# A change to a kernel

A Trainium2 kernel in raw Bass. Each change is traced through the code before it is run; then its result is given, and at the end why.

## The inputs

From the reference program:

~~~python
kernel_name = 'mk_recurrent_d2_jaxref_r8_05c400'
~~~

The reference program's inputs, by name, type and shape:

~~~text
L0_attn_X: float32 [4, 1024, 128]
L0_attn_W_qkv: float32 [128, 3072]
L0_attn_W_out: float32 [1024, 128]
L0_ffn_router_w: float32 [8, 128]
L0_ffn_w_fc: float32 [8, 512, 128]
L0_ffn_w_proj: float32 [8, 128, 512]
L0_ffn_shared_fc: float32 [512, 128]
L0_ffn_shared_proj: float32 [128, 512]
L1_attn_dt: float32 [64]
L1_attn_A: float32 [64]
L1_attn_Bmat: float32 [128, 64]
L1_attn_C: float32 [64, 128]
L1_attn_D: float32 [128]
L1_attn_norm_w: float32 [128]
L1_ffn_w_gate: float32 [352, 128]
L1_ffn_w_up: float32 [352, 128]
L1_ffn_w_down: float32 [128, 352]
~~~

## The kernel

This version passes the check below. Parts that the changes do not touch are left out, as marked.

~~~python
import concourse.bass as bass
from concourse import mybir
from contextlib import ExitStack
F32 = mybir.dt.float32
F32R = mybir.dt.float32r
U32 = mybir.dt.uint32
ALU = mybir.AluOpType
ACT = mybir.ActivationFunctionType
AX = mybir.AxisListType
B, T, D = 4, 1024, 128
NT = B * T
P = 128
TILES = NT // P
TPB = T // P
CH = 512
NCH = NT // CH
H, DH = 16, 64
PAIRS = H // 2
RING = 8
ADD0 = 8
E, FF = 8, 512
ROUTED = 2 * NT // CH + E - 1
ROW = D + 1
FT = FF // P
S = 64
INNER = 352
# ... lines 27 to 30 left out
def attention_early(nc, ctx, g):
    sb, pb, sem = g.scope(ctx)
    g.qkv = sb("qkv_raw", [P, PAIRS, 3, 2 * DH], F32)
    g.wout = sb("wout_raw", [P, PAIRS, D], F32)
    g.w_hi = sb("w_hi", [P, 2, 2 * DH], F32R)
    g.w_lo = sb("w_lo", [P, 2, 2 * DH], F32R)
# ... lines 37 to 55 left out
def layer0_norm_and_router(nc, ctx, g):
    sb, pb, sem = g.scope(ctx)
# ... lines 58 to 76 left out
    before = sb("before", [P, P], F32)
# ... lines 78 to 96 left out
    x_in = [sem(f"x_in{b}") for b in range(B)]
# ... lines 98 to 104 left out
    xt_ready = sem("xt_ready")
    hi_done = sem("hi_done")
    lo_done = sem("lo_done")
# ... lines 108 to 115 left out
    def tiles(b):
        return slice(b * TPB, (b + 1) * TPB)
    def cols(b):
        return slice(b * T, (b + 1) * T)
    with nc.Block() as block:
        @block.sync
        def _(sp):
# ... lines 123 to 133 left out
            rows, blank_rows = (t.rearrange("(k p n) d -> k p (n d)", k=4, p=P) for t in (g.rows, g.inp["blank_d"]))
# ... lines 135 to 138 left out
        def _(pool):
# ... lines 140 to 155 left out
            pool.sem_inc(g.add_done, ADD0 - 1)
# ... lines 157 to 160 left out
        def _(act):
            for b in range(B):
                act.wait_ge(xt_ready, b + 1)
                nc.scalar.activation(g.xh[:, cols(b)], ps_t[b % 2][:, :], ACT.Copy).then_inc(hi_done, 1)
# ... lines 165 to 168 left out
            nc.scalar.activation(g.w_hi[:, :, :], g.qkv[:, 0, 0:2, :], ACT.Copy).then_inc(g.w_staged, 1)
            act.wait_ge(gap_done, B)
            nc.scalar.activation(ratio[:, :], gap[:, :], ACT.Exp).then_inc(ratio_done, 1)
        @block.vector
        def _(v):
# ... lines 174 to 179 left out
            def moments(b):
                v.wait_ge(x_in[b], 16)
# ... lines 182 to 189 left out
                nc.vector.tensor_scalar(var_eps[:, b, :], mv[:, b, :, 1], LN_EPS, None, ALU.add).then_inc(var_done, 1)
# ... lines 191 to 196 left out
            def low(b):
                v.wait_ge(hi_done, b + 1)
                nc.vector.tensor_tensor(g.xl[:, cols(b)], ps_t[b % 2][:, :], g.xh[:, cols(b)].bitcast(F32), ALU.subtract).then_inc(lo_done, 1)
            def two_largest(b):
# ... lines 201 to 209 left out
                nc.vector.tensor_tensor(gap[:, r], top[:, r, 1], top[:, r, 0], ALU.subtract).then_inc(gap_done, 1)
# ... lines 211 to 217 left out
                nc.vector.tensor_tensor(picks[:, r, :], pick[0][:, r, :], pick[1][:, r, :], ALU.add).then_inc(picks_done, 1)
# ... lines 219 to 222 left out
            nc.vector.tensor_tensor(rw_lo[:, :], rw_raw[:, :], rw_hi[:, :].bitcast(F32), ALU.subtract).then_inc(rw_done, 1)
# ... lines 224 to 269 left out
        def _(pe):
            def transposed(b):
                pe.wait_ge(xn_done, b + 1)
                if b >= 2:
                    pe.wait_ge(lo_done, b - 1)
                for t in range(TPB):
                    ins = nc.tensor.transpose(ps_t[b % 2][:, t * P:(t + 1) * P], x_tok[:, b * TPB + t, :], g.ident[:, :])
                ins.then_inc(xt_ready, 1)
            def router(b):
                pe.wait_ge(lo_done, b + 1)
                if b >= 2:
                    pe.wait_ge(lg_done, b - 1)
                for t in range(TPB):
                    tok = slice(b * T + t * P, b * T + (t + 1) * P)
                    out = ps_lg[b % 2][:, t * E:(t + 1) * E]
                    nc.tensor.matmul(out, g.xh[:, tok], rw_hi[:, :], start=True, stop=False)
                    nc.tensor.matmul(out, g.xh[:, tok], rw_lo[:, :], start=False, stop=False)
                    ins = nc.tensor.matmul(out, g.xl[:, tok], rw_hi[:, :], start=False, stop=True)
                ins.then_inc(lg_ready, 1)
            pe.wait_ge(consts_in, 7 * 16)
            pe.wait_ge(rw_done, 2)
            transposed(0)
            transposed(1)
            router(0)
            transposed(2)
            router(1)
            transposed(3)
            router(2)
            router(3)
            pe.wait_ge(picks_done, B)
            pe.wait_ge(mh_done, 2)
# ... lines 301 to 506 stand in the diff
                nc.scalar.activation(r[:, q % NZ, :], ps_z[q % NZ][:, :], ACT.Relu).then_inc(relu_done, 1)
            def high(i, q):
                act.wait_ge(sq_done, NZ + i * NB + q + 1)
# ... lines 510 to 654 stand in the diff
    KT = T // P
    STEPS = 2 * KT
    VISITS = STEPS // 2
    SCALE = DH ** -0.5
    QW = 2 * FF * E // N
    QUARTERS = 2 * FF // QW
    EARLY = 3
    PARTS = 4
    ADDS = KT - 1
    P0 = 2
    PRESETS = 6
    HEADS = [slice(x * DH, (x + 1) * DH) for x in range(2)]
    qkv, wout, w_hi, w_lo, wv_hi, wv_lo, wo = g.qkv, g.wout, g.w_hi, g.w_lo, g.wv_hi, g.wv_lo, g.wo
    probs, psum_k, mask, ones, ones_r, mxw, V = g.probs, g.psum_k, g.mask, g.ones, g.ones_r, g.mxw, g.V
    w_in, preset, w_staged, wlo_staged, add_done = g.attn_w_in, g.preset, g.w_staged, g.wlo_staged, g.add_done
    k_hi, k_lo, q_hi, q_lo = ([sb(f"{name}{p}", [P, T], F32R) for p in range(2)] for name in ("k_hi", "k_lo", "q_hi", "q_lo"))
    shift = [sb(f"shift{h}", [P, CH], F32R) for h in range(2)]
    V_next = sb("V_next", [P, TPB, 4 * DH], F32)
    xs_hi = sb("xs_hi", [P, T], F32R)
    xs_lo = sb("xs_lo", [P, T], F32R)
# ... lines 675 to 681 left out
    we = sb("we_raw", [P, QW], F32)
# ... lines 683 to 688 left out
    ps_x = pb("ps_x", [P, CH])
# ... lines 690 to 698 left out
    hi_done = sem("qk_hi_done")
# ... lines 700 to 716 left out
    LAST = ["out0", "den1", "out1"]
# ... lines 718 to 720 left out
    READ = {"a": xa_done, "v": xv_done}
# ... lines 722 to 744 left out
    def chunk(name):
# ... lines 746 to 750 left out
    with nc.Block() as block:
        @block.sync
        def _(sp):
            def move(p):
                sp.dma_start(V[p][:, :, :], V_next[:, :, p * 2 * DH:(p + 1) * 2 * DH]).then_inc(v_moved[p], 16)
            def expert_part(n):
                rows, col = bass.ds(n // QUARTERS * P, P), n % QUARTERS * QW
                sp.wait_ge(we_lo_done, n + 1)
                sp.dma_start(g.w_split[rows, bass.ds(col, QW)], we_hi[:, :].bitcast(F32)).then_inc(we_out, 16)
                sp.dma_start(g.w_split[rows, bass.ds(col + 2 * FF, QW)], we_lo[:, :].bitcast(F32)).then_inc(we_out, 16)
            def load_part(n):
                sp.dma_start(we[:, :], g.inp["experts_d"][bass.ds(n // QUARTERS * P, P), bass.ds(n % QUARTERS * QW, QW)]).then_inc(we_in, 16)
# ... lines 763 to 765 left out
            with sp.Fori(0, N // 2) as i:
# ... lines 767 to 770 left out
                sp.dma_start(xs_hi[:, :].bitcast(F32), g.xh[:, batch].bitcast(F32)).then_inc(xs_in, 16)
                sp.dma_start(xs_lo[:, :].bitcast(F32), g.xl[:, batch].bitcast(F32)).then_inc(xs_in, 16)
# ... lines 773 to 782 left out
        def _(pe):
            def bank_free(n, name):
                names = FIRST if n is None else LAST if n is N else LIST
                at = names.index(name)
# ... lines 787 to 791 left out
            def projection(n, name, b):
                bank_free(n, name)
                if name == "K0":
                    pe.wait_ge(w_staged, 1 if n is None else n + 2)
                    pe.wait_ge(wlo_staged, 1 if n is None else n + 2)
                c = "QKV".index(name[0])
                tok = bass.ds(b * T + int(name[1]) * CH, CH)
# ... lines 799 to 801 left out
            def v_rows(n, name, par):
                bank_free(n, name)
                two = int(name[1]) + (par * 2 if n is not None else 0)
                if n is None:
                    hi, lo, w = g.xh, g.xl, slice(0, 2)
                else:
                    hi, lo, w = xs_hi, xs_lo, bass.ds((n // 2 + 1) % (PAIRS // 2) * 2, 2)
                    if two == 0:
                        pe.wait_ge(xs_in, n // 2 * 32 + 32)
                for t in range(2):
                    tok = slice((two * 2 + t) * P, (two * 2 + t + 1) * P)
# ... lines 813 to 895 left out
            for n, par in pairs(pe):
                b = (n + 1) // PAIRS % B
                for t in range(STEPS):
                    p = t // 2
                    unit, i = maximum(t)
                    other = 1 - par if unit > 1 else par
# ... lines 902 to 936 left out
        def _(act):
            def stage(n, par):
# ... lines 939 to 942 left out
            def read(n, name, par):
# ... lines 944 to 948 left out
                elif name[0] == "V":
                    two = int(name[1]) + (0 if n is None else 2 - 2 * par)
                    rows = V_next[:, two * 2:two * 2 + 2, :].rearrange("p t d -> p (t d)")
# ... lines 952 to 1041 left out
            def low(n, name, par):
                hi, lo = (k_hi, k_lo) if name[0] == "K" else (q_hi, q_lo)
                v.wait_ge(hi_done, rounded(n, name))
                nc.vector.tensor_tensor(lo[par][:, chunk(name)], ps_x[:, :], hi[par][:, chunk(name)].bitcast(F32), ALU.subtract).then_inc(xv_done, 1)
# ... lines 1046 to 1154 left out
def layer1(nc, ctx, g):
    sb, pb, sem = g.scope(ctx)
# ... lines 1157 to 1160 left out
    HALF = T // CH
    LAST = NCH - 1
# ... lines 1163 to 1201 left out
    up = sb("up", [P, 2, INNER], F32)
# ... lines 1203 to 1212 left out
    ps_x = ps_a[:, 0:CH]
# ... lines 1214 to 1216 left out
    ps_o = ps_d[:, 0:CH]
    x_in = [sem(f"x1_in{b}") for b in range(B)]
    c_in = sem("l1_consts_in")
    w_in = sem("l1_weights_in")
# ... lines 1221 to 1234 left out
    y_ready = sem("y_ready")
    y_done = sem("y_done")
# ... lines 1237 to 1257 left out
    o_done = sem("o_done")
    stored = sem("stored")
    def rows(b):
        return slice(b * TPB, (b + 1) * TPB)
    def blocks(ap):
        return ap.rearrange("p (n k) -> p n k", k=BLK)
# ... lines 1264 to 1288 left out
    with nc.Block() as block:
# ... lines 1290 to 1354 left out
            def body(c):
                n = streams_before(c)
                if not first(c):
                    pool.wait_ge(hT_ready, c)
                for i, end in enumerate((A_END, 2 * QS if no_input(c) else B_END)):
                    pool.wait_ge(q_step, steps_before(c) + end)
                    scaled(hq[:, i * HT:(i + 1) * HT, :].rearrange("p t (n k) -> p (t n) k", k=BLK), q_h[i],
                           n + i).then_inc(hq_done, 1)
                    if i == 0 and not last(c):
                        hidden(c + 1, 0)
                        hidden(c + 1, 1)
                if not no_input(c):
                    quantised_input(c + 3, steps_before(c) + X_END, n + 2)
            chunks(body)(pool)
        @block.scalar
        def _(act):
# ... lines 1371 to 1374 left out
            def weights():
                act.wait_ge(wT_ready, 1)
                for k in range(2):
                    nc.scalar.activation(wT_gu[:, k * INNER:(k + 1) * INNER], ps_c[:, k * CH:k * CH + INNER], ACT.Copy)
                for j, (lo, n) in enumerate(IB):
                    ins = nc.scalar.activation(wT_dn[0:n, j, :], ps_d[0:n, j * P:(j + 1) * P], ACT.Copy)
                ins.then_inc(wT_done, 1)
# ... lines 1382 to 1404 left out
            def gate(c):
                act.wait_ge(dn_ready, c + 1)
                if not first(c):
                    act.wait_ge(pr2_done, c)
                nc.scalar.activation(g1[:, :], ps_x, ACT.Silu).then_inc(g1_done, 1)
# ... lines 1410 to 1435 left out
            def body(c):
                if not first(c):
                    gate(c - 1)
                if not no_hidden(c):
                    input_T(c + 2)
                if first(c):
                    recurrence(0)
                if not no_result(c):
                    finish(c - 2)
                act.wait_ge(hT_ready, c + 1)
                for j, (lo, n) in enumerate(IB):
                    ins = nc.scalar.activation(hqT[0:n, j, :], ps_h[j][0:n, :], ACT.Copy)
                ins.then_inc(hT_done, 1)
                if not no_hidden(c):
                    gate_up(c + 2)
                if first(c):
                    recurrence(1)
# ... lines 1453 to 1457 left out
        def _(v):
# ... lines 1459 to 1476 left out
            def moments(b):
# ... lines 1478 to 1482 left out
                gate = g.gate[:, b * T:(b + 1) * T]
# ... lines 1484 to 1528 left out
            def body(c):
                hA, hB = ((h[:, bass.ds(c % 2, 1), i * HT:(i + 1) * HT, :].rearrange("p a t (n k) -> p (a t n) k", k=BLK),
                           *(a[:] for a in q_h[i])) for i in range(2))
                v.wait_ge(h_done, c * TC + HT)
                if not first(c):
                    v.wait_ge(hq_done, 2 * c - 1)
                quantise(nc, v, q_step, steps_before(c), [hA])
                if not no_result(c):
                    gated(c - 2)
                v.wait_ge(h_done, c * TC + TC)
                if not first(c):
                    v.wait_ge(hq_done, 2 * c)
                if no_input(c):
                    quantise(nc, v, q_step, steps_before(c) + QS, [hB])
                else:
                    v.wait_ge(xq_done, c + 3)
                    quantise(nc, v, q_step, steps_before(c) + QS, [hB, (input_rows(c + 3), *(a[:] for a in q_x))])
                if first(c):
                    states_of(1)
# ... lines 1548 to 1560 left out
        def _(pe):
            def attended(b):
                if b >= 2:
                    pe.wait_ge(x1_done, b - 1)
                for t in range(TPB):
                    tok = slice(b * T + t * P, b * T + (t + 1) * P)
                    ins = nc.tensor.transpose((ps_a, ps_b)[b % 2][:, t * P:(t + 1) * P], g.sT[:, tok], g.ident[:, :])
                ins.then_inc(prT_ready, 1)
            def weights():
                pe.wait_ge(wq_done, 2)
                pe.wait_ge(ud_done, 1)
                for k in range(2):
                    for j, (lo, n) in enumerate(IB):
                        nc.tensor.transpose(ps_c[:, k * CH + lo:k * CH + lo + n], wq_gu[0:n, 3 * k + j, :], g.ident[0:n, 0:n])
                for j, (lo, n) in enumerate(IB):
                    ins = nc.tensor.transpose(ps_d[0:n, j * P:(j + 1) * P], wq_dn[:, lo:lo + n], g.ident[:, :])
                ins.then_inc(wT_ready, 1)
# ... lines 1578 to 1599 left out
            def gate_up(c):
                pe.wait_ge(xqT_done, c + 1)
                for t in range(TC):
                    if not first(c) or t >= 2:
                        pe.wait_ge(sg_done, c * TC + t - 1)
                    tok = slice(t * P, (t + 1) * P)
                    nc.tensor.matmul(ps_gate[t % 2], xqT[:, tok], wT_gu[:, 0:INNER], start=True, stop=True)
                    nc.tensor.matmul(ps_up[t % 2], xqT[:, tok], wT_gu[:, INNER:2 * INNER], start=True, stop=True).then_inc(gu_ready, 1)
            def token_rows(c):
                pe.wait_ge(pr2_done, c + 1)
                for t in range(TC):
                    o = ps_o[:, t * P:(t + 1) * P]
                    nc.tensor.matmul(o, pr2[:, t * P:(t + 1) * P], g.ident[:, :], start=True, stop=False)
                    ins = nc.tensor.matmul(o, g.ident[:, :], x1[:, bass.ds(c * TC + t, 1), :].rearrange("p a d -> p (a d)"), start=False, stop=True)
                ins.then_inc(o_ready, 1)
# ... lines 1615 to 1622 left out
            pe.wait_ge(x1_done, B)
# ... lines 1624 to 1629 left out
            def recurrence(half):
                for c in range(half * NCH // 2, (half + 1) * NCH // 2):
                    q, k = divmod(c, HALF)
                    pe.wait_ge(scan_done, q // 2 + 1)
                    if c >= 2:
                        pe.wait_ge(y_done, c - 1)
                    r = slice(q % 2 * S, (q % 2 + 1) * S)
                    nc.tensor.matmul(ps_h[c % 2], cmat[r, :], states[r, q // 2, k * CH:(k + 1) * CH], start=True, stop=True).then_inc(y_ready, 1)
            def body(c):
                if not first(c):
                    pe.wait_ge(g1_done, c)
                if not no_hidden(c):
                    input_T(c + 2)
                if first(c):
                    pe.wait_ge(ud_done, B)
                    recurrence(0)
                    pe.wait_ge(y_done, NCH // 2)
                elif no_result(c):
                    pe.wait_ge(y_done, NCH)
                else:
                    token_rows(c - 2)
                    pe.wait_ge(o_done, c - 1)
                pe.wait_ge(hq_done, 2 * c + 2)
                for j, (lo, n) in enumerate(IB):
                    for t in range(TC):
                        ins = nc.tensor.transpose(ps_h[j][0:n, t * P:(t + 1) * P], hq[:, t, lo:lo + n], g.ident[:, :])
                ins.then_inc(hT_ready, 1)
                if not no_hidden(c):
                    gate_up(c + 2)
                pe.wait_ge(hT_done, c + 1)
                for j, (lo, n) in enumerate(IB):
                    ins = nc.tensor.matmul(ps_x, wT_dn[0:n, j, :], hqT[0:n, j, :], start=j == 0, stop=j == 2)
                ins.then_inc(dn_ready, 1)
                if first(c):
                    recurrence(1)
            chunks(body)(pe)
            token_rows(LAST - 1)
            pe.wait_ge(o_done, LAST)
            token_rows(LAST)
class Shared:
    def __init__(self, nc):
        self.nc = nc
    def scope(self, ctx):
        nc = self.nc
        def sb(name, shape, dt):
            return ctx.enter_context(nc.sbuf_tensor(name, shape, dt))
        def pb(name, shape):
            return ctx.enter_context(nc.psum_tensor(name, shape, F32))
        def sem(name):
            return ctx.enter_context(nc.semaphore(name))
        return sb, pb, sem
def program(nc, args, out):
    g = Shared(nc)
    g.inp = args
    g.out = out
    g.rows = nc.dram_tensor("rows", (ROUTED * CH, ROW), F32, kind="Internal").ap()
    g.w_split = nc.dram_tensor("w_split", (E * P, 4 * FF), F32, kind="Internal").ap()
    g.results = nc.dram_tensor("results", (2 * NT + ROUTED * CH, D), F32, kind="Internal").ap()
    with ExitStack() as ctx:
        sb, pb, sem = g.scope(ctx)
        g.ident = sb("ident", [P, P], F32)
        g.x_tok = sb("x_tok", [P, NT], F32)
        g.gate = g.x_tok
        g.sT = sb("sT", [P, NT], F32)
        with ExitStack() as layer0:
            sb0, _, _ = g.scope(layer0)
            g.xh = sb0("xh", [P, NT], F32R)
            g.xl = sb0("xl", [P, NT], F32R)
            g.weight = sb0("weight", [P, 2, TILES], F32)
            g.pos = sb0("pos", [P, 2, TILES], U32)
            g.tile_w = sb0("tile_w", [P, ROUTED], U32)
            with ExitStack() as early:
                attention_early(nc, early, g)
                with ExitStack() as stage:
                    layer0_norm_and_router(nc, stage, g)
# ... lines 1705 to 1713 stand in the diff
    c = np.ascontiguousarray
    def both(fc, proj):
        n = fc.shape[0]
        up = fc.transpose(0, 2, 1)
        dn = proj.transpose(0, 2, 1).reshape(n, FT, P, D).transpose(0, 2, 1, 3).reshape(n, P, FF)
        return c(np.concatenate([up, dn], axis=2).reshape(n * P, 2 * FF))
    wq = a["L0_attn_W_qkv"].reshape(D, PAIRS, 2 * DH, 3)
    carry = np.ones((P, E, TILES), np.float32)
    carry[:, :, 0] = 0.0
    blank = np.zeros((ROUTED * CH, ROW), np.uint32)
    blank[:, D] = 2 * NT + np.arange(ROUTED * CH)
    mask = np.zeros((2, DH, 4), np.float32)
    for j in range(4):
        mask[:, j, j] = -1.0
    return {
        "X": c(a["L0_attn_X"]),
        "ident_d": np.eye(P, dtype=np.float32),
        "iota8_d": c(np.broadcast_to(np.arange(E, dtype=np.float32), (P, E))),
        "router_wT": c(a["L0_ffn_router_w"].T),
        "before_d": np.triu(np.ones((P, P), np.float32), 1),
        "carry_d": carry,
        "tile_no_d": c(np.broadcast_to(np.arange(ROUTED, dtype=np.float32), (P, ROUTED))),
# ... lines 1736 to 1759 left out
    for name, value in layouts(np, {k: np.asarray(v) for k, v in inputs.items()}).items():
# ... lines 1761 to 1766 left out
~~~

## The check

Each version is built for the chip and then run in the instruction-level simulator with its race detector on. The run must end, and the outputs must be finite and agree with the reference within bounds. A version can fail by a data race, a semaphore race, a deadlock, NaN or inf, wrong values, a read of memory that it has not written, or a refusal by the build. The simulator fills memory that was never written with NaN and refuses most reads of bytes that still belong to an earlier tile.

## Change 1, to the kernel above

~~~diff
--- before.py
+++ after.py
@@ -301,206 +301,199 @@
             ones_of = picks[:, :, :].rearrange("p t e -> p (t e)")
             nc.tensor.matmul(ps_n[0][:, :], before[:, :], ones_of, start=True, stop=True).then_inc(n_ready, 1)
             nc.tensor.matmul(ps_n[1][:, :], ones[:, :], ones_of, start=True, stop=True).then_inc(n_ready, 1)
-def expert_tiles(nc, ctx, g, routed):
+def expert_tiles(nc, ctx, g):
     sb, pb, sem = g.scope(ctx)
-    tag = "r_" if routed else "s_"
-    NTI = ROUTED if routed else NCH
     NS = 4
-    NI = -(-NTI // NS)
+    NTI = ROUTED + NCH
     NB = NS * FT
-    LAST = NI - 1
-    NTL = NTI - LAST * NS
-    NBL = NTL * FT
+    LOOP = (1, ROUTED // NS)
+    LAST = (NTI - 1) // NS
     LAG = 5
     SPLIT = 2
     NZ = 4
     NH = 8
     NO = 2
-    NW = NS if routed else 1
     NX = 2
-    r = sb(tag + "relu", [P, NZ, CH], F32)
-    r2 = sb(tag + "relu2", [P, NH, CH], F32)
-    h_hi = sb(tag + "h_hi", [P, NH, CH], F32R)
-    h_lo = sb(tag + "h_lo", [P, NH, CH], F32R)
-    if routed:
-        w = [sb(f"{tag}w{s}", [P, 4 * FF], F32R) for s in range(NS)]
-        w_hi = [t[:, 0:2 * FF] for t in w]
-        w_lo = [t[:, 2 * FF:4 * FF] for t in w]
-        w_row = [sb(f"{tag}w_row{s}", [P, 1], U32) for s in range(NS)]
-        x_raw = [sb(f"{tag}x_raw{s}", [P, CH // P, ROW], F32) for s in range(NS)]
-        x_hi = [sb(f"{tag}x_hi{s}", [P, CH], F32R) for s in range(NX)]
-        x_lo = [sb(f"{tag}x_lo{s}", [P, CH], F32R) for s in range(NX)]
-        oT = [sb(f"{tag}oT{s}", [P, CH], F32) for s in range(NO)]
-        y_row = [sb(f"{tag}y_row{s}", [P, CH // P, D], F32) for s in range(NS)]
-        y_at = [sb(f"{tag}y_at{s}", [P, CH // P, 1], U32) for s in range(NS)]
-    else:
-        w_raw = sb("s_w_raw", [P, 2 * FF], F32)
-        w_hi = [sb("s_w_hi", [P, 2 * FF], F32R)]
-        w_lo = [sb("s_w_lo", [P, 2 * FF], F32R)]
-        oT_all = sb("s_oT", [P, NT], F32)
-        y = [sb(f"y{k}", [P, TILES, D], F32) for k in range(2)]
-    ps_z = [pb(f"{tag}ps_z{i}", [P, CH]) for i in range(NZ)]
-    ps_o = [pb(f"{tag}ps_o{i}", [P, CH]) for i in range(NO)]
-    ps_2 = pb(tag + "ps_2", [P, 2 * CH])
-    ps_x, ps_y = ps_2[:, 0:CH], ps_2[:, CH:2 * CH]
-    w_in = [sem(f"{tag}w_in{s}") for s in range(NS if routed else 1)]
-    z_ready = sem(tag + "z_ready")
-    relu_done = sem(tag + "relu_done")
-    sq_done = sem(tag + "sq_done")
-    hi_done = sem(tag + "hi_done")
-    lo_done = sem(tag + "lo_done")
-    down_done = sem(tag + "down_done")
-    o_done = sem(tag + "o_done")
-    y_ready = sem(tag + "y_ready")
-    if routed:
-        x_in = [sem(f"x_in{s}") for s in range(NS)]
-        row_done = sem("row_done")
-        at_done = sem("at_done")
-        places_begun = sem("places_begun")
-        store_begun = sem("store_begun")
-        weights_begun = sem("weights_begun")
-        xt_ready = sem("xt_ready")
-        xhi_done = sem("xhi_done")
-        xlo_done = sem("xlo_done")
-        y_done = sem("y_done")
-        y_out = [sem(f"y_out{s}") for s in range(NS)]
-    else:
-        whi_done = sem("s_whi_done")
-        wlo_done = sem("s_wlo_done")
-        y_in = [[sem(f"y_in{b}{k}") for k in range(2)] for b in range(B)]
-        sum_step = sem("sum_step")
-        sum_done = sem("sum_done")
-        gate_done = sem("gate_done")
-    def is_int(i, value):
-        return isinstance(i, int) and i == value
+    NY = 2
+    r = sb("e_relu", [P, NZ, CH], F32)
+    r2 = sb("e_relu2", [P, NH, CH], F32)
+    h_hi = sb("e_h_hi", [P, NH, CH], F32R)
+    h_lo = sb("e_h_lo", [P, NH, CH], F32R)
+    w = [sb(f"e_ew{s}", [P, 4 * FF], F32R) for s in range(NS)]
+    ws_raw = sb("e_ws_raw", [P, 2 * FF], F32)
+    ws = sb("e_ws", [P, 4 * FF], F32R)
+    x_raw = [sb(f"e_x_raw{s}", [P, CH // P, ROW], F32) for s in range(NS)]
+    x_hi = [sb(f"e_x_hi{s}", [P, CH], F32R) for s in range(NX)]
+    x_lo = [sb(f"e_x_lo{s}", [P, CH], F32R) for s in range(NX)]
+    oT = [sb(f"e_oT{s}", [P, CH], F32) for s in range(NO)]
+    y_row = [sb(f"e_y_row{s}", [P, CH // P, D], F32) for s in range(NS)]
+    y_at = [sb(f"e_y_at{s}", [P, CH // P, 1], U32) for s in range(NS)]
+    y = [[sb(f"e_y{k}{s}", [P, CH // P, D], F32) for k in range(2)] for s in range(NY)]
+    ps_z = [pb(f"e_ps_z{i}", [P, CH]) for i in range(NZ)]
+    ps_o = [pb(f"e_ps_o{i}", [P, CH]) for i in range(NO)]
+    ps_x = pb("e_ps_x", [P, CH])
+    ps_y = pb("e_ps_y", [P, CH])
+    w_in = [sem(f"e_w_in{s}") for s in range(NS)]
+    ws_in = sem("e_ws_in")
+    wshi_done = sem("e_wshi_done")
+    wslo_done = sem("e_wslo_done")
+    x_in = [sem(f"e_x_in{s}") for s in range(NS)]
+    at_done = sem("e_at_done")
+    xt_ready = sem("e_xt_ready")
+    xhi_done = sem("e_xhi_done")
+    xlo_done = sem("e_xlo_done")
+    z_ready = sem("e_z_ready")
+    relu_done = sem("e_relu_done")
+    sq_done = sem("e_sq_done")
+    hi_done = sem("e_hi_done")
+    lo_done = sem("e_lo_done")
+    down_done = sem("e_down_done")
+    o_done = sem("e_o_done")
+    y_ready = sem("e_y_ready")
+    y_done = sem("e_y_done")
+    y_out = [sem(f"e_y_out{s}") for s in range(NS)]
+    store_begun = sem("e_store_begun")
+    y_in = [sem(f"e_y_in{s}") for s in range(NY)]
+    sum_done = sem("e_sum_done")
+    gate_done = sem("e_gate_done")
+    def at(i, s):
+        return i * NS + s
     def near(i, k, n):
-        if k < 0:
-            return None if is_int(i, 0) else (i - 1, k + n)
-        if is_int(i, LAST):
-            return (i, k) if k < n * NTL // NS else None
-        return (i, k) if k < n else (i + 1, k - n)
-    def blocks(i):
-        return range(NBL if is_int(i, LAST) else NB)
+        turn, k = divmod(k, n)
+        j = i + turn if turn else i
+        if isinstance(i, int) and not 0 <= j * n + k < NTI * n // NS:
+            return None
+        return j, k
     def tile(i, s):
         return near(i, s, NS)
     def blk(i, q):
         return near(i, q, NB)
+    def is_routed(i, s):
+        return not isinstance(i, int) or at(i, s) < ROUTED
+    def tiles(i):
+        return [s for s in range(NS) if not isinstance(i, int) or at(i, s) < NTI]
     def turns(eng, body):
         body(0)
-        if LAST > 1:
-            with eng.Fori(1, LAST) as i:
-                body(i)
-        body(LAST)
-    def batch_at(i, s):
-        t = i * NS + s
-        return t // 2 - 2 if t % 2 == 0 and t >= 4 else None
+        with eng.Fori(*LOOP) as i:
+            body(i)
+        for i in range(LOOP[1], LAST + 1):
+            body(i)
+    def tail(lag, n):
+        last = NTI * n // NS
+        return [divmod(k, n) for k in range(last - lag, last)]
+    def on_pool(i, s):
+        return isinstance(i, int) and at(i, s) >= ROUTED + 2
     with nc.Block() as block:
         @block.sync
         def _(sp):
-            if not routed:
-                sp.dma_start(w_raw[:, :], g.inp["shared_d"]).then_inc(w_in[0], 16)
-                for b in range(B):
-                    for k in range(2):
-                        first = k * NT + b * T
-                        sp.dma_start(y[k][:, b * TPB:(b + 1) * TPB, :],
-                                     g.results[first:first + T, :].rearrange("(n p) d -> p n d", p=P)).then_inc(y_in[b][k], 16)
-                return
-            def load(i, s):
-                sp.dma_start(x_raw[s][:, :, :], g.rows[bass.ds((i * NS + s) * CH, CH), :].rearrange("(n p) d -> p n d", p=P)).then_inc(x_in[s], 16)
-            def reload(i, s):
-                sp.wait_ge(xt_ready, (i - 1) * NS + s + 1)
-                sp.wait_ge(at_done, (i - 1) * NS + s + 1)
-                load(i, s)
+            def rows(i, s):
+                if not (isinstance(i, int) and i == 0):
+                    sp.wait_ge(xt_ready, at(i, s) - NS + 1)
+                    sp.wait_ge(at_done, at(i, s) - NS + 1)
+                sp.dma_start(x_raw[s][:, :, :], g.rows[bass.ds(at(i, s) * CH, CH), :].rearrange("(n p) d -> p n d", p=P)).then_inc(x_in[s], 16)
+            def weights(i, s):
+                first = sp.value_load(g.tile_w[0:1, bass.ds(at(i, s), 1)], min_val=0, max_val=(E - 1) * P)
+                if not (isinstance(i, int) and i == 0):
+                    sp.wait_ge(down_done, NH + (at(i, s) - NS + 1) * FT)
+                sp.dma_start(w[s][:, :].bitcast(F32), g.w_split[bass.ds(first, P), :]).then_inc(w_in[s], 16)
+            def sums(v):
+                s = v % NY
+                if v >= NY:
+                    sp.wait_ge(sum_done, v - NY + 1)
+                for k in range(2):
+                    sp.dma_start(y[s][k][:, :, :],
+                                 g.results[k * NT + v * CH:k * NT + (v + 1) * CH, :].rearrange("(n p) d -> p n d", p=P)).then_inc(y_in[s], 16)
+            rows(0, 0)
+            weights(0, 0)
+            rows(0, 1)
+            weights(0, 1)
+            sp.dma_start(ws_raw[:, :], g.inp["shared_d"]).then_inc(ws_in, 16)
+            for s in range(2, NS):
+                rows(0, s)
+                weights(0, s)
+            with sp.Fori(*LOOP) as i:
+                for s in range(NS):
+                    rows(i, s)
+                    weights(i, s)
+            for u in range(LOOP[1] * NS, ROUTED):
+                rows(*divmod(u, NS))
+                weights(*divmod(u, NS))
             for s in range(NS):
-                load(0, s)
-            with sp.Fori(1, LAST) as i:
-                for s in range(NS):
-                    reload(i, s)
-            for s in range(NTL):
-                reload(LAST, s)
+                sp.wait_ge(y_out[s], 64 * len(range(s, ROUTED, NS)))
+            for v in range(NCH):
+                sums(v)
         @block.tensor
         def _(pe):
             def tokens(i, s):
                 pe.wait_ge(x_in[s], i * 16 + 16)
-                if not (is_int(i, 0) and s == 0):
-                    pe.wait_ge(xlo_done, i * NS + s)
+                if not (isinstance(i, int) and at(i, s) == 0):
+                    pe.wait_ge(xlo_done, at(i, s))
                 for t in range(CH // P):
                     ins = nc.tensor.transpose(ps_x[:, t * P:(t + 1) * P], x_raw[s][:, t, 0:D], g.ident[:, :])
                 ins.then_inc(xt_ready, 1)
+            def weights_of(i, s):
+                return w[s] if is_routed(i, s) else ws
             def up(i, q):
                 s, j = divmod(q, FT)
                 if j == 0:
-                    if routed:
-                        pe.wait_ge(xlo_done, i * NS + s + 1)
+                    if is_routed(i, s):
+                        pe.wait_ge(xlo_done, at(i, s) + 1)
                         pe.wait_ge(w_in[s], i * 16 + 16)
-                    elif is_int(i, 0) and s == 0:
-                        pe.wait_ge(wlo_done, 1)
+                    else:
+                        pe.wait_ge(wslo_done, 1)
                 pe.wait_ge(relu_done, i * NB + q + 1)
-                w = slice(j * P, (j + 1) * P)
-                if routed:
+                hi, lo = slice(j * P, (j + 1) * P), slice(2 * FF + j * P, 2 * FF + (j + 1) * P)
+                if is_routed(i, s):
                     xh, xl = x_hi[s % NX][:, :], x_lo[s % NX][:, :]
                 else:
-                    chunk = bass.ds((i * NS + s) * CH, CH)
+                    chunk = slice((at(i, s) - ROUTED) * CH, (at(i, s) - ROUTED + 1) * CH)
                     xh, xl = g.xh[:, chunk], g.xl[:, chunk]
-                wh, wl = w_hi[s % NW], w_lo[s % NW]
+                we = weights_of(i, s)
                 z = ps_z[q % NZ][:, :]
-                nc.tensor.matmul(z, wh[:, w], xh, start=True, stop=False)
-                nc.tensor.matmul(z, wh[:, w], xl, start=False, stop=False)
-                nc.tensor.matmul(z, wl[:, w], xh, start=False, stop=True).then_inc(z_ready, 1)
+                nc.tensor.matmul(z, we[:, hi], xh, start=True, stop=False)
+                nc.tensor.matmul(z, we[:, hi], xl, start=False, stop=False)
+                nc.tensor.matmul(z, we[:, lo], xh, start=False, stop=True).then_inc(z_ready, 1)
             def down(i, q):
                 s, j = divmod(q, FT)
                 if j == 0:
-                    pe.wait_ge(o_done, i * NS + s + 1)
-                pe.wait_ge(lo_done, i * NB + q + 1)
-                w = slice(FF + j * P, FF + (j + 1) * P)
-                wh, wl = w_hi[s % NW], w_lo[s % NW]
+                    pe.wait_ge(o_done, at(i, s) + 1)
+                pe.wait_ge(lo_done, NH + i * NB + q + 1)
+                hi, lo = slice(FF + j * P, FF + (j + 1) * P), slice(3 * FF + j * P, 3 * FF + (j + 1) * P)
+                we = weights_of(i, s)
                 o = ps_o[s % NO][:, :]
-                nc.tensor.matmul(o, wh[:, w], h_hi[:, q % NH, :], start=j == 0, stop=False)
-                nc.tensor.matmul(o, wl[:, w], h_hi[:, q % NH, :], start=False, stop=False)
-                nc.tensor.matmul(o, wh[:, w], h_lo[:, q % NH, :], start=False, stop=j == FT - 1).then_inc(down_done, 1)
+                nc.tensor.matmul(o, we[:, hi], h_hi[:, q % NH, :], start=j == 0, stop=False)
+                nc.tensor.matmul(o, we[:, lo], h_hi[:, q % NH, :], start=False, stop=False)
+                nc.tensor.matmul(o, we[:, hi], h_lo[:, q % NH, :], start=False, stop=j == FT - 1).then_inc(down_done, 1)
             def token_rows(i, s):
-                pe.wait_ge(o_done, NO + i * NS + s + 1)
-                pe.wait_ge(y_done, i * NS + s + 1)
+                pe.wait_ge(o_done, NO + at(i, s) + 1)
+                pe.wait_ge(y_done, at(i, s) + 1)
                 for t in range(CH // P):
                     ins = nc.tensor.transpose(ps_y[:, t * P:(t + 1) * P], oT[s % NO][:, t * P:(t + 1) * P], g.ident[:, :])
                 ins.then_inc(y_ready, 1)
-            def shared_rows(b):
-                pe.wait_ge(o_done, NO + 2 * b + 2)
-                if b:
-                    pe.wait_ge(sum_step, b)
-                for t in range(TPB):
-                    ins = nc.tensor.transpose(ps_2[:, t * P:(t + 1) * P], oT_all[:, b * T + t * P:b * T + (t + 1) * P], g.ident[:, :])
-                ins.then_inc(y_ready, 1)
             def body(i):
-                for q in blocks(i):
-                    s, j = divmod(q, FT)
-                    up(i, q)
-                    if routed and j == 0 and tile(i, s + 1):
-                        tokens(*tile(i, s + 1))
-                    if blk(i, q - LAG):
-                        down(*blk(i, q - LAG))
-                    if routed and j == 0 and tile(i, s - 3):
-                        token_rows(*tile(i, s - 3))
-                    if not routed and j == 0 and batch_at(i, s) is not None:
-                        shared_rows(batch_at(i, s))
+                for s in tiles(i):
+                    for j in range(FT):
+                        q = s * FT + j
+                        up(i, q)
+                        if j == 0 and tile(i, s + 1) and is_routed(*tile(i, s + 1)):
+                            tokens(*tile(i, s + 1))
+                        if blk(i, q - LAG):
+                            down(*blk(i, q - LAG))
+                        if j == 0 and tile(i, s - 3):
+                            token_rows(*tile(i, s - 3))
             pe.sem_inc(down_done, NH)
             pe.sem_inc(y_ready, NO)
-            if routed:
-                tokens(0, 0)
+            tokens(0, 0)
             turns(pe, body)
-            for q in range(NBL - LAG, NBL):
-                down(LAST, q)
-            if routed:
-                for s in range(NTL - 3, NTL):
-                    token_rows(LAST, s)
-                return
-            for b in range(2, B):
-                shared_rows(b)
+            for i, q in tail(LAG, NB):
+                down(i, q)
+            for i, s in tail(3, NS):
+                token_rows(i, s)
         @block.scalar
         def _(act):
             def tokens(i, s):
-                act.wait_ge(xt_ready, i * NS + s + 1)
-                nc.scalar.activation(x_hi[s % NX][:, :], ps_x, ACT.Copy).then_inc(xhi_done, 1)
+                act.wait_ge(xt_ready, at(i, s) + 1)
+                nc.scalar.activation(x_hi[s % NX][:, :], ps_x[:, :], ACT.Copy).then_inc(xhi_done, 1)
             def relu(i, q):
                 act.wait_ge(z_ready, i * NB + q + 1)
                 act.wait_ge(sq_done, i * NB + q + 1)
@@ -510,145 +503,124 @@
                 act.wait_ge(down_done, i * NB + q + 1)
                 nc.scalar.activation(h_hi[:, q % NH, :], r2[:, q % NH, :], ACT.Copy).then_inc(hi_done, 1)
             def result(i, s):
-                act.wait_ge(down_done, NH + (i * NS + s + 1) * FT)
-                if routed:
-                    act.wait_ge(y_ready, i * NS + s + 1)
-                    dst = oT[s % NO][:, :]
-                else:
-                    dst = oT_all[:, bass.ds((i * NS + s) * CH, CH)]
-                nc.scalar.activation(dst, ps_o[s % NO][:, :], ACT.Copy).then_inc(o_done, 1)
+                act.wait_ge(down_done, NH + (at(i, s) + 1) * FT)
+                act.wait_ge(y_ready, at(i, s) + 1)
+                nc.scalar.activation(oT[s % NO][:, :], ps_o[s % NO][:, :], ACT.Copy).then_inc(o_done, 1)
             def token_rows(i, s):
-                act.wait_ge(y_ready, NO + i * NS + s + 1)
-                if not is_int(i, 0):
+                act.wait_ge(y_ready, NO + at(i, s) + 1)
+                if not (isinstance(i, int) and i == 0):
                     act.wait_ge(y_out[s], i * 64)
-                nc.scalar.activation(y_row[s][:, :, :].rearrange("p t d -> p (t d)"), ps_y, ACT.Copy).then_inc(y_done, 1)
-            def gate(b):
-                act.wait_ge(sum_done, b + 1)
-                rows = g.gate[:, b * TPB * D:(b + 1) * TPB * D]
-                nc.scalar.activation(rows, rows, ACT.Silu).then_inc(gate_done, 1)
+                nc.scalar.activation(y_row[s][:, :, :].rearrange("p t d -> p (t d)"), ps_y[:, :], ACT.Copy).then_inc(y_done, 1)
+            def gate(v):
+                act.wait_ge(sum_done, v + 1)
+                part = g.gate[:, v * CH:(v + 1) * CH]
+                nc.scalar.activation(part, part, ACT.Silu).then_inc(gate_done, 1)
             def body(i):
-                for q in blocks(i):
-                    s, j = divmod(q, FT)
-                    relu(i, q)
-                    if blk(i, q - SPLIT):
-                        high(*blk(i, q - SPLIT))
-                    if routed and j == 0 and tile(i, s + 1):
-                        tokens(*tile(i, s + 1))
-                    if routed and j == 1 and tile(i, s - 3):
-                        token_rows(*tile(i, s - 3))
-                    if j == 3 and tile(i, s - 2):
-                        result(*tile(i, s - 2))
+                for s in tiles(i):
+                    for j in range(FT):
+                        q = s * FT + j
+                        relu(i, q)
+                        if blk(i, q - SPLIT):
+                            high(*blk(i, q - SPLIT))
+                        if j == 0 and tile(i, s + 1) and is_routed(*tile(i, s + 1)):
+                            tokens(*tile(i, s + 1))
+                        if j == 1 and tile(i, s - 3) and is_routed(*tile(i, s - 3)):
+                            token_rows(*tile(i, s - 3))
+                        if j == 3 and tile(i, s - 2):
+                            result(*tile(i, s - 2))
             act.sem_inc(relu_done, NZ)
             act.sem_inc(o_done, NO)
-            if routed:
-                act.sem_inc(y_done, 1)
-                tokens(0, 0)
-            else:
-                act.wait_ge(w_in[0], 16)
-                nc.scalar.activation(w_hi[0][:, :], w_raw[:, :], ACT.Copy).then_inc(whi_done, 1)
+            act.sem_inc(y_done, 1)
+            tokens(0, 0)
+            act.wait_ge(ws_in, 16)
+            nc.scalar.activation(ws[:, 0:2 * FF], ws_raw[:, :], ACT.Copy).then_inc(wshi_done, 1)
             turns(act, body)
-            for q in range(NBL - SPLIT, NBL):
-                high(LAST, q)
-            for s in range(NTL - 2, NTL):
-                result(LAST, s)
-            if routed:
-                for s in range(NTL - 3, NTL):
-                    token_rows(LAST, s)
-                return
-            for b in range(B):
-                gate(b)
+            for i, q in tail(SPLIT, NB):
+                high(i, q)
+            for i, s in tail(2, NS):
+                result(i, s)
+            for v in range(NCH):
+                gate(v)
         @block.gpsimd
         def _(pool):
-            if not routed:
-                return
-            def weight_rows(i, s):
-                if not is_int(i, 0):
-                    pool.wait_ge(down_done, NH + ((i - 1) * NS + s + 1) * FT)
-                nc.gpsimd.tensor_copy(w_row[s][:, :], g.tile_w[:, bass.ds(i * NS + s, 1)]).then_inc(row_done, 1)
-            def weights(s):
-                nc.gpsimd.indirect_dma_start(w[s][:, :].bitcast(F32), None, g.w_split[:, :],
-                                             bass.IndirectOffsetOnAxis(ap=w_row[s][:, 0:1], axis=0)).then_inc(w_in[s], 16)
-            def places(i, s):
-                pool.wait_ge(x_in[s], i * 16 + 16)
-                if not is_int(i, 0):
-                    pool.wait_ge(y_out[s], i * 64)
-                pool.sem_inc(places_begun, 1)
-                nc.gpsimd.tensor_copy(y_at[s][:, :, :], x_raw[s][:, :, D:ROW].bitcast(U32)).then_inc(at_done, 1)
             def store(i, s):
-                pool.wait_ge(at_done, i * NS + s + 1)
-                pool.wait_ge(y_done, i * NS + s + 2)
+                pool.wait_ge(at_done, at(i, s) + 1)
+                pool.wait_ge(y_done, at(i, s) + 2)
                 pool.sem_inc(store_begun, 1)
                 for t in range(CH // P):
                     nc.gpsimd.indirect_dma_start(g.results[:, :], bass.IndirectOffsetOnAxis(ap=y_at[s][:, t, 0:1], axis=0),
                                                  y_row[s][:, t, :], None).then_inc(y_out[s], 16)
-            def turn(i):
-                for s in range(NTL if is_int(i, LAST) else NS):
-                    ahead = tile(i, s + NS - 1)
-                    if ahead:
-                        weight_rows(*ahead)
-                        pool.wait_ge(row_done, ahead[0] * NS + ahead[1] + 1)
-                        pool.sem_inc(weights_begun, 1)
-                        weights(ahead[1])
-                    if tile(i, s - 3):
-                        store(*tile(i, s - 3))
-                    places(i, s)
-            for s in range(NS - 1):
-                weight_rows(0, s)
-            pool.wait_ge(row_done, NS - 1)
-            for s in range(NS - 1):
-                weights(s)
-            turns(pool, turn)
-            for s in range(NTL - 3, NTL):
-                store(LAST, s)
-            for s in range(NS):
-                pool.wait_ge(y_out[s], 64 * (NI if s < NTL else LAST))
+            def square(i, q):
+                pool.wait_ge(sq_done, NZ + i * NB + q)
+                pool.wait_ge(relu_done, NZ + i * NB + q + 1)
+                pool.wait_ge(lo_done, i * NB + q + 1)
+                nc.gpsimd.tensor_tensor(r2[:, q % NH, :], r[:, q % NZ, :], r[:, q % NZ, :], ALU.mult).then_inc(sq_done, 1)
+            with pool.Fori(0, ROUTED // NS) as i:
+                for s in range(NS):
+                    store(i, s)
+            for u in range(ROUTED // NS * NS, ROUTED):
+                store(*divmod(u, NS))
+            for u in range(ROUTED, NTI):
+                i, s = divmod(u, NS)
+                if on_pool(i, s):
+                    for j in range(FT):
+                        square(i, s * FT + j)
         @block.vector
         def _(v):
             def tokens(i, s):
-                v.wait_ge(xhi_done, i * NS + s + 1)
-                nc.vector.tensor_tensor(x_lo[s % NX][:, :], ps_x, x_hi[s % NX][:, :].bitcast(F32), ALU.subtract).then_inc(xlo_done, 1)
+                v.wait_ge(xhi_done, at(i, s) + 1)
+                nc.vector.tensor_tensor(x_lo[s % NX][:, :], ps_x[:, :], x_hi[s % NX][:, :].bitcast(F32), ALU.subtract).then_inc(xlo_done, 1)
+            def places(i, s):
+                v.wait_ge(x_in[s], i * 16 + 16)
+                if not (isinstance(i, int) and i == 0):
+                    v.wait_ge(y_out[s], i * 64)
+                nc.vector.tensor_copy(y_at[s][:, :, :], x_raw[s][:, :, D:ROW].bitcast(U32)).then_inc(at_done, 1)
             def square(i, q):
                 v.wait_ge(relu_done, NZ + i * NB + q + 1)
+                v.wait_ge(lo_done, i * NB + q + 1)
                 nc.vector.tensor_tensor(r2[:, q % NH, :], r[:, q % NZ, :], r[:, q % NZ, :], ALU.mult).then_inc(sq_done, 1)
             def low(i, q):
                 v.wait_ge(hi_done, i * NB + q + 1)
                 nc.vector.tensor_tensor(h_lo[:, q % NH, :], r2[:, q % NH, :], h_hi[:, q % NH, :].bitcast(F32), ALU.subtract).then_inc(lo_done, 1)
             gate = g.gate[:, :].rearrange("p (t d) -> p t d", d=D)
-            def weighted(b):
-                v.wait_ge(y_ready, NO + b + 1)
+            def weighted(i, s):
+                u = at(i, s)
+                n = u - ROUTED
+                v.wait_ge(y_ready, NO + u + 1)
+                v.wait_ge(y_in[n % NY], n // NY * 32 + 32)
                 for k in range(2):
-                    v.wait_ge(y_in[b][k], 16)
-                    for t in range(b * TPB, (b + 1) * TPB):
-                        other = ps_2[:, t % TPB * P:(t % TPB + 1) * P] if k == 0 else gate[:, t, :]
-                        ins = nc.vector.scalar_tensor_tensor(gate[:, t, :], y[k][:, t, :], g.weight[:, k, t:t + 1], other, ALU.mult, ALU.add)
-                    ins.then_inc((sum_step, sum_done)[k], 1)
+                    for t in range(CH // P):
+                        tok = n * CH // P + t
+                        other = ps_y[:, t * P:(t + 1) * P] if k == 0 else gate[:, tok, :]
+                        ins = nc.vector.scalar_tensor_tensor(gate[:, tok, :], y[n % NY][k][:, t, :], g.weight[:, k, tok:tok + 1],
+                                                             other, ALU.mult, ALU.add)
+                    ins.then_inc((y_done, sum_done)[k], 1)
                     if k == 0:
-                        v.wait_ge(sum_step, b + 1)
+                        v.wait_ge(y_done, u + 2)
             def body(i):
-                for q in blocks(i):
-                    s, j = divmod(q, FT)
-                    square(i, q)
-                    if blk(i, q - SPLIT):
-                        low(*blk(i, q - SPLIT))
-                    if not routed:
-                        if j == 0 and batch_at(i, s) is not None:
-                            weighted(batch_at(i, s))
-                        continue
-                    if j == 0 and tile(i, s + 1):
-                        tokens(*tile(i, s + 1))
+                for s in tiles(i):
+                    for j in range(FT):
+                        q = s * FT + j
+                        if not on_pool(i, s):
+                            square(i, q)
+                        if blk(i, q - SPLIT):
+                            low(*blk(i, q - SPLIT))
+                        if j == 0 and tile(i, s + 1) and is_routed(*tile(i, s + 1)):
+                            tokens(*tile(i, s + 1))
+                        if j == 2 and tile(i, s - 1) and is_routed(*tile(i, s - 1)):
+                            places(*tile(i, s - 1))
+                        if j == 1 and tile(i, s - 3) and not is_routed(*tile(i, s - 3)):
+                            weighted(*tile(i, s - 3))
+            v.sem_inc(lo_done, NH)
             v.sem_inc(sq_done, NZ)
-            if routed:
-                tokens(0, 0)
-            else:
-                v.wait_ge(whi_done, 1)
-                nc.vector.tensor_tensor(w_lo[0][:, :], w_raw[:, :], w_hi[0][:, :].bitcast(F32), ALU.subtract).then_inc(wlo_done, 1)
+            tokens(0, 0)
+            v.wait_ge(wshi_done, 1)
+            nc.vector.tensor_tensor(ws[:, 2 * FF:4 * FF], ws_raw[:, :], ws[:, 0:2 * FF].bitcast(F32), ALU.subtract).then_inc(wslo_done, 1)
             turns(v, body)
-            for q in range(NBL - SPLIT, NBL):
-                low(LAST, q)
-            if routed:
-                return
-            for b in range(2, B):
-                weighted(b)
+            for i, q in tail(SPLIT, NB):
+                low(i, q)
+            for i, s in tail(3, NS):
+                weighted(i, s)
 def layer0_attention(nc, ctx, g):
     sb, pb, sem = g.scope(ctx)
     N = B * PAIRS
@@ -1705,9 +1677,7 @@
                 with ExitStack() as stage:
                     layer0_attention(nc, stage, g)
             with ExitStack() as stage:
-                expert_tiles(nc, stage, g, True)
-            with ExitStack() as stage:
-                expert_tiles(nc, stage, g, False)
+                expert_tiles(nc, stage, g)
         with ExitStack() as stage:
             layer1(nc, stage, g)
 def layouts(np, a):
~~~

### Trace

1. Hunks in order.
 - Head of `expert_tiles`: the routed and shared calls become one. `NTI = ROUTED + NCH`. New buffers are `ws_raw`, `ws` and `y[s][k]`; `w_row`, `oT_all` and the full-size `y` go. PSUM is 4+2+1+1 banks. Semaphores are renamed, and `near`, `tail`, `turns`, `is_routed`, `on_pool` are rewritten.
 - Sync: it now loads the weights through `value_load`, plus `ws_raw`, and reloads the sums after the `y_out` waits.
 - Tensor: shared tiles use `ws`, `g.xh`, `g.xl`; `lo_done` is offset by NH.
 - Scalar: `ws` high part, `result` into `oT`, `gate` per chunk.
 - Pool: stores, then squares of the late tiles on `sq_done`.
 - Vector: `places`, `weighted` per chunk, a `lo_done` wait in `square`.
 - `program`: one call.

2. Constants. ROUTED = 16+7 = 23, NCH = 8, NTI = 31, `LOOP = (1, 5)`, `LAST = 7`, NB = 16, 124 blocks. `turns` emits 0, a loop over 1..4, then 5, 6, 7. Tiles 20, 21, 22 are (5,0..2), shared tiles are 23..30, and `tiles(7)` is 0..2. In the loop `is_routed` is always true; the furthest look-ahead is (5,0) = 20, which is routed. `near(0,-1)` gives (-1,3), so None; `near(7,4-1)` is 31, so None. Tails: `tail(5,16)` is 119..123 and the body ends at down 118; `tail(2,16)` is 122, 123; `tail(3,4)` is 28..30; `tail(2,4)` is 29, 30. Nothing is skipped or doubled.

3. Space in bytes per partition. Outer: 512 + 4×16384 + 256 + 256 + 92 = 66652. Local: `r` 8192, `r2`/`h_hi`/`h_lo` 49152, `w` 32768, `ws_raw` 4096, `ws` 8192, `x_raw` 8256, `x_hi`/`x_lo` 8192, `oT` 4096, `y_row` 8192, `y_at` 64, `y` 8192, together 139392. The total is 206044 against about 212,800 (the Trainium skill's SBUF page: about 208 KiB usable). It fits by about 6,800. PSUM takes all 8 banks, as before. The local semaphores number 33.

4. Weight load. `first = sp.value_load(g.tile_w[0:1, ...])` replaces a gather by `w_row[s][:, 0:1]`. Does one register stand for 128 rows? `w_split` is written in rows `n // QUARTERS * P` onwards, P per expert, and partition p needs row e·P+p, so partition 0 holds e·P, at most 896 = `max_val`. The lines that fill `tile_w` are left out; it was a legal row index for the gather. The writer lies in an earlier Block. The columns `at(i, s)` stay at most 22. WAR: `down_done >= NH + (at-NS+1)*FT`; tile 4 waits for 12, that is 8 plus tile 0's four downs, the last reads of `w[0]`. `w_in[s]` receives its next 16 only after PE passed the previous wait.

5. Row load. `rows` waits for `xt_ready` and `at_done` at at-3. Tile 4 needs both at 1. PE transposes tile 0 in the prologue; vector does `places(0,0)` at tile 1, j = 2. Both readers of `x_raw[0]` are finished. Can sync block the ring? `weights(1,0)` waits for down block 3, which PE issues at block 8 (tile 2). Tile 4's tokens are wanted at tile 3, and `rows(1,0)` precedes that wait. `rows(1,1)`, wanted at tile 4, follows it. No cycle.

6. `places` on vector. Tile n runs at tile n+1; `y_out[s] >= i*64` means store(n-4) landed, freeing `y_at[s]`. Store(n-4) needs `y_done >= n-2`, from scalar at tile n-1, j = 1. That is earlier in every queue. In the loop's first trip `near(i,-1)` gives i-1 = 0, so the wait is for 0. Tile 22's places run at tile 23, (5,3). The copied numbers stay under 8192+11776 = 19968, below 2^24, so even an FP32 datapath would keep them exact.

7. Two engines on `sq_done`. Vector squares tiles 0..24 (blocks 0..99), pool squares 25..30. Can either engine's increments mix? Pool's first wait is `sq_done >= 4 + 100`, which is all of vector's. Each later pool square waits for `NZ + b`, all earlier ones. The increments form one chain, so scalar's `sq_done >= b+1` and `NZ+b+1` each name a definite square. The slot `r2[b%8]`: `lo_done >= b+1` with 8 preset means low(b-8) is done, and low waited for high(b-8). Slot `r`: relu(b) waits for square b-4. Pool's operands are FP32 in SBUF, legal there, and no pool square reads another's output.

8. Does pool reach its squares? It first ends store(22), which waits for `y_done >= 24`: scalar's `token_rows` of tile 22 at tile 25, j = 1, after relu 101 and high 99. Relu 101 wants square 97, high 99 wants square 99, both vector's. PE's `token_rows(22)` comes after up(100) and down(95), also free of square 100. The queue advances.

9. `lo_done` preset. `v.sem_inc(lo_done, NH)` stands first, and PE waits for `NH + b + 1`. Vector's own `square(b)` waits for low(b-8), which precedes it in its queue. Closed.

10. Shared weights. `ws_raw` DMA, `ws_in` 16, scalar writes columns 0:1024, `wshi_done`; vector subtracts into 1024:2048, `wslo_done`; PE waits `wslo_done` at each shared j = 0. `hi` and `lo` slices give up 0:512 and 1024:1536, down 512:1024 and 1536:2048. These match `w_split`'s layout of high at `col`, low at `col + 2*FF`.

11. `ps_y` and `y_done`, now raised by scalar and then vector. The preset is 1. PE's transpose of tile u waits for u+1. For u = 23 that is 24, given by scalar's tile 22. Vector's `weighted(23)` waits for `y_ready >= 26`, so its increment to 25 follows scalar's last; it then waits for 25 before k = 1, which orders the gate read. PE(24) waits for 25, so no collision on that bank. `oT[u%2]`: `result(u)` waits for `y_ready >= u+1`, that is transpose u-2. `ps_o`: down(u) waits for `o_done >= u+1`, result u-2.

12. Sums. Sync waits for `y_out` 384, 384, 384, 320; stores per slot are 6, 6, 6, 5. So every result row has landed before it is read. Slot v%2 waits for `sum_done >= v-1`; `y_in[n%2] >= n//2*32+32` takes both DMAs (n = 7: 128). `weighted(23)` at tile 26, j = 1 may stall vector for store(22), but that store needs only tile 25's steps before any stalled instruction. Token column 4n+t matches `v*CH` in `gate(v)`, which waits for `sum_done >= v+1`. `scalar_tensor_tensor` has one PSUM tensor input, which is legal. No printed access in this block uses `x_tok` except as gate.

13. Boundary of `x_hi`/`x_lo`. Scalar's write for tile u waits for `xt_ready >= u+1`; PE transposes u after up(u-1,0), so after all of up(u-2). The PE page says matmuls complete in program order. Nothing writes these slots after tile 22.

14. Weighing. No fault was followed to a failure. The riskiest accesses are pool's squares on the shared `sq_done`, closed by `pool.wait_ge(sq_done, NZ + i * NB + q)`, and the `value_load` of `tile_w`, whose writer is left out. What remains is space with about 6.6 KiB spare and that load's builder rules. The forecast is a pass.

Verdict before the run: it passes the check (chance of passing: 86 in 100).

### Result

The version passed the check. It also gave the right result on a Trainium2 chip.

## Why change 1 passed

A near version failed with a data race:

~~~text
RaceCondition: Single-core race (core 0)
READ(e_h_hi) without proper synchronization with prior op WRITE(e_h_hi) which is Activation instruction #956, but this READ is only synchronized with Activation instructions through #954.
Prior Instruction I-4103 : ACT Activation wait:S[e_down_done]>=1 out=[dt.float32r@e_h_hi_set:[[4096, 128], [1, 512]]] in=[dt.float32@e_relu2_set:[[4096, 128], [1, 512]], 0, 1, 0] func=ActivationFunctionType.Copy  update:S[e_hi_done]++1
[cut]
~~~

From that version to this one:

~~~diff
--- before.py
+++ after.py
@@ -458,5 +458,5 @@
                 if j == 0:
                     pe.wait_ge(o_done, at(i, s) + 1)
-                pe.wait_ge(lo_done, i * NB + q + 1)
+                pe.wait_ge(lo_done, NH + i * NB + q + 1)
                 hi, lo = slice(FF + j * P, FF + (j + 1) * P), slice(3 * FF + j * P, 3 * FF + (j + 1) * P)
                 we = weights_of(i, s)
~~~

The easiest place to break is the new preset. `v.sem_inc(lo_done, NH)` puts 8 into `lo_done`, so that `square` on either engine can wait for `lo_done >= b+1`, meaning low(b-8). Every other wait on `lo_done` must then be shifted by 8. The one in `down` is: `pe.wait_ge(lo_done, NH + i * NB + q + 1)`. It is met only after low(b), which itself waited for high(b), so `h_hi` and `h_lo` are both written.

The near version kept `i * NB + q + 1` there. down(0) then asks for 1, which the preset alone satisfies. The message shows this: a READ of `e_h_hi` lacks synchronization with ACT #956, an Activation waiting `S[e_down_done]>=1`. By `act.wait_ge(down_done, i * NB + q + 1)` that is high(0). The message does not print the reader; likely it is the first matmul of down(0). The one-line difference cures that race.

The rule comes from the code's arithmetic: a preset moves every threshold on that semaphore. Elsewhere, `pool.wait_ge(sq_done, NZ + i * NB + q)` places pool's first square at 104, after all 100 vector squares. `v.wait_ge(y_ready, NO + u + 1)` keeps vector's first `y_done` increment after scalar's last.

The trace in hindsight. Step 9 names the deciding offset and closes it correctly, though briefly; it does not say that without NH down(0) would pass at once. Step 14 instead ranked pool's squares and the `value_load` as riskiest. The recounts agree: 31 tiles, 124 blocks, 206044 bytes with about 6,800 spare, 33 semaphores, `sq_done` 104, `y_out` 384, 384, 384, 320. Step 4 rested on left-out lines that fill `tile_w`, and step 14 left the space margin and the load's builder rules open. The simulator pass settles that the build accepts both and that the loaded rows give right values; the separate chip run gave the right result as well.

To carry over. When a change presets a semaphore so that one kind of wait can look back by a ring's depth, recompute every other wait on it, and check that the first consumer cannot be satisfied by the preset alone.
